# A change to a kernel

A Trainium2 kernel in Tile. Each change is traced through the code before it is run; then its result is given, and at the end why.

## The inputs

From the reference program:

~~~python
kernel_name = 'mk_xattn_seq_d2_seqx_r4_93c8c7'
~~~

The reference program's inputs, by name, type and shape:

~~~text
x: float32 [4, 512, 320]
ctx_768: float32 [4, 1601, 192]
L0_xattn_n1_g: float32 [320]
L0_xattn_n1_b: float32 [320]
L0_xattn_q1: float32 [320, 320]
L0_xattn_k1: float32 [320, 320]
L0_xattn_v1: float32 [320, 320]
L0_xattn_o1_w: float32 [320, 320]
L0_xattn_o1_b: float32 [320]
L0_xattn_n2_g: float32 [320]
L0_xattn_n2_b: float32 [320]
L0_xattn_q2: float32 [320, 320]
L0_xattn_k2: float32 [192, 320]
L0_xattn_v2: float32 [192, 320]
L0_xattn_o2_w: float32 [320, 320]
L0_xattn_o2_b: float32 [320]
L0_xattn_n3_g: float32 [320]
L0_xattn_n3_b: float32 [320]
L0_xattn_ff_w1: float32 [320, 2560]
L0_xattn_ff_b1: float32 [2560]
L0_xattn_ff_w2: float32 [1280, 320]
L0_xattn_ff_b2: float32 [320]
L1_xattn_n1_g: float32 [320]
L1_xattn_n1_b: float32 [320]
L1_xattn_q1: float32 [320, 320]
L1_xattn_k1: float32 [320, 320]
L1_xattn_v1: float32 [320, 320]
L1_xattn_o1_w: float32 [320, 320]
L1_xattn_o1_b: float32 [320]
L1_xattn_n2_g: float32 [320]
L1_xattn_n2_b: float32 [320]
L1_xattn_q2: float32 [320, 320]
L1_xattn_k2: float32 [192, 320]
L1_xattn_v2: float32 [192, 320]
L1_xattn_o2_w: float32 [320, 320]
L1_xattn_o2_b: float32 [320]
L1_xattn_n3_g: float32 [320]
L1_xattn_n3_b: float32 [320]
L1_xattn_ff_w1: float32 [320, 2560]
L1_xattn_ff_b1: float32 [2560]
L1_xattn_ff_w2: float32 [1280, 320]
L1_xattn_ff_b2: float32 [320]
~~~

## The kernel

This version passes the check below. Parts that the changes do not touch are left out, as marked.

~~~python
from collections import deque
from contextlib import ExitStack
import concourse.bass as bass
import concourse.tile as tile
from concourse import mybir
from concourse.masks import make_identity
from concourse._compat import with_exitstack
F32 = mybir.dt.float32
F32R = mybir.dt.float32r
I32 = mybir.dt.int32
AF = mybir.ActivationFunctionType
ALU = mybir.AluOpType
AX = mybir.AxisListType
PSUM = bass.MemoryType.PSUM
B, N, D = 4, 512, 320
S2, CTX = 1601, 192
H, DH = 20, 16
FF = 4 * D
L = 2
EPS = 1e-5
P = 128
NQ = N // P
W = N // 2
G, HG = 5, 4
GD = HG * DH
SLOT = 32
GT = GD // SLOT
VW = DH + 1
NC2 = (S2 + P - 1) // P
DK = [(0, 0, 112), (1, 112, 112), (2, 224, 96)]
CK = [(0, 0, 96), (1, 96, 96)]
KB = CTX // 32
QT = (NC2 - 1) * 32
TAIL = S2 - 4 * QT
PIECE = 140
HALF = (QT + 32) // 2
NHC = FF // P
AHEAD = 8
PARTS = [(0, 2 * HG), (2 * HG, H)]
FK = [(0, 0, P), (1, P, P)]
REST = D - 2 * P
NAMES = (
    "n1_g n1_b q1 k1 v1 o1_w o1_b n2_g n2_b q2 k2 v2 o2_w o2_b n3_g n3_b ff_w1 ff_b1 ff_w2 ff_b2"
).split()
class Pace:
    def __init__(self):
        self.at = {"PE": 0.0, "ACT": 0.0, "DVE": 0.0}
        self.free = [i * 1e-6 for i in range(8)]
        self.ready = [0.0] * 8
        self.bank_of = {}
        self.tiles = {}
        self.mode = None
        self.opens = {}
    def first(self):
        i = min(range(8), key=lambda i: self.free[i])
        assert self.free[i] < 1e8, self.bank_of
        return i
    def give(self, i, t):
        self.bank_of = {n: k for n, k in self.bank_of.items() if k != i}
        self.bank_of[t.tensor.name] = i
        self.opens[i] = self.free[i]
        self.free[i] = 1e9
    def unread(self, t):
        b = self.bank_of[t.tensor.name]
        self.free[b] = self.ready[b]
    def see(self, r):
        i = r.ins
        kind = type(i).__name__
        banks = {self.bank_of.get(x.bass_ap.tensor.name) for x in list(i.ins) + list(i.outs) if hasattr(x, "bass_ap")}
        banks.discard(None)
        sizes = []
        for x in list(i.outs) + list(i.ins):
            if hasattr(x, "bass_ap"):
                n = 1
                for _, k in list(x.ap)[1:]:
                    n *= k
                sizes.append(n)
        if kind == "InstMatmult":
            (b,) = banks
            mode = tuple(i.tile_size or (P, P))
            if mode != self.mode:
                self.at["PE"] = max([self.at["PE"], *self.tiles.values()]) + 0.25
                self.tiles, self.mode = {}, mode
            pos = tuple(i.tile_position or (0, 0))
            self.at["PE"] = max(self.at["PE"], self.opens.get(b, 0.0) + 0.1)
            one = i.ins[0].dtype == F32R
            cost = max(sizes[0] * (1 if one else 4) / 2280, 0.06)
            self.tiles[pos] = max(self.tiles.get(pos, 0.0), self.at["PE"]) + cost
            self.ready[b] = self.tiles[pos]
            return r
        eng = "ACT" if "Activat" in str(i.engine) else "DVE"
        n = max(sizes)
        cost, more, late = (0.112 + n / 1400, 0.16, 0.1) if eng == "ACT" else (0.065 + n / 960, 0.16, 0.17)
        if eng == "DVE" and not banks:
            cost = 0.13 + n / 5900 if "Transpose" in kind else 0.18 + n / 960
        start = max([self.at[eng]] + [self.ready[b] + late for b in banks])
        self.at[eng] = start + cost
        for b in banks:
            self.free[b] = start + cost + more
        return r
def slices(n, k):
    out, at = [], 0
    for i in range(k):
        w = n // k + (i < n % k)
        out.append((at, w))
        at += w
    return out
@with_exitstack
def kernel_body(ctx: ExitStack, tc: tile.TileContext, x, context, ws, out):
    nc = tc.nc
    dma = nc.sync.dma_start
    const = ctx.enter_context(tc.tile_pool(name="const", bufs=1))
    wpool = ctx.enter_context(tc.tile_pool(name="weights", bufs=1))
    one = ctx.enter_context(tc.tile_pool(name="one", bufs=1))
    two = ctx.enter_context(tc.tile_pool(name="two", bufs=2))
    three = ctx.enter_context(tc.tile_pool(name="three", bufs=3))
    dram = ctx.enter_context(tc.tile_pool(name="dram", bufs=1, space=bass.MemoryType.DRAM))
    ps = ctx.enter_context(tc.tile_pool(name="ps", bufs=1, space=PSUM))
    pace_of = Pace()
    see = pace_of.see
    def bank(name, shape=(P, 512)):
        i = pace_of.first()
        t = ps.tile(list(shape), F32, tag=f"bank{i}", name=name)
        pace_of.give(i, t)
        return t
    ctx.enter_context(tc.manual_schedule())
    ident = const.tile([P, P], F32, name="ident")
    make_identity(nc, ident)
    mvs = [const.tile([P, 6, 2], F32, name=f"mv{i}") for i in range(2)]
    for mv in mvs:
        nc.gpsimd.memset(mv[:, NQ:], 1.0)
    columns_of = const.tile([P, NC2 * H * VW + SLOT - VW], F32, name="vals")
    nc.gpsimd.memset(columns_of, 1.0)
    vals = columns_of[:, : NC2 * H * VW].rearrange("p (c h w) -> p c h w", h=H, w=VW)
    nmax = [const.tile([P, (HG + 1) * NQ], F32, name=f"nmax{i}") for i in range(2)]
    for nm in nmax:
        nc.gpsimd.memset(nm[:, HG * NQ :], 0.0)
    kbuf = [const.tile([P, 4 * QT + P], F32, name=f"kT{i}") for i in range(4)]
    qbuf = [const.tile([P, 2, 2, N // 2], F32, name=f"q{i}") for i in range(5)]
    mrows = [const.tile([P, N], F32, name=f"m{i}") for i in range(2)]
    for m in mrows:
        nc.gpsimd.memset(m, 0.0)
    units_of = const.tile([P, P], F32, name="units")
# ... lines 144 to 147 left out
    xrows = [const.tile([P, NQ * D + W3 - D], F32, name=f"x{b}") for b in range(B)]
# ... lines 149 to 152 left out
    def load_x(b):
        src = x[b].rearrange("(c p) d -> p c d", p=P)
        def part(t):
            dma(out=xs[b][:, t], in_=src[:, t])
            loaded[b] = clock["round"] if t == NQ - 1 else 1 << 30
        return [lambda t=t: part(t) for t in range(NQ)]
    wself = wpool.tile([P, 9 * D], F32, name="wself")
    wq1, wk1, wv1 = (wself[:, i * 3 * D : (i + 1) * 3 * D].rearrange("p (k d) -> p k d", d=D) for i in range(3))
    wo = wpool.tile([P, 3, D], F32, name="wo")
    w1 = wpool.tile([P, 2, 2 * FF], F32, name="w1")
# ... lines 163 to 167 left out
    w1r = wpool.tile([P, FF], F32, name="w1r")
    w2 = wpool.tile([P, NHC, D], F32, name="w2")
# ... lines 170 to 177 left out
    own = const.tile([P, 7, N], F32, name="pr")
# ... lines 179 to 185 left out
    def half_place():
        these = outs[at_place["kind"]]
        these.rotate(1)
        return these[0]
    def place():
        these = places[at_place["kind"]]
        at_place["i"] = (at_place["i"] + 1) % len(these)
        return these[at_place["i"]]
    b1 = wpool.tile([P, 2 * NHC], F32, name="b1")
    brow = [wpool.tile([P, D], F32, name=f"brow{i}") for i in range(2)]
    lng = [wpool.tile([P, 3], F32, name=f"lng{i}") for i in range(3)]
    lnb = [wpool.tile([P, 3], F32, name=f"lnb{i}") for i in range(3)]
    loads = deque()
    def now(fs):
        for f in fs:
            f()
    def load_rows(t, w, chunks):
        return [lambda k=k, at=at, n=n: dma(out=t[:n, k, :], in_=w[at : at + n, :]) for k, at, n in chunks]
    def load_columns(t, v, chunks):
        with nc.allow_non_contiguous_dma(reason="a vector's elements go to partitions"):
            for k, at, n in chunks:
                dma(out=t[:n, k : k + 1], in_=v[at : at + n].rearrange("(p o) -> p o", o=1))
    def load_row(t, v):
        dma(out=t, in_=v.rearrange("(o d) -> o d", o=1).to_broadcast([P, D]))
    def load_bias(l, i):
        if i > 2:
            l, i = l + 1, i - 3
        if l < L:
            load_row(brow[(3 * l + i) % 2], ws[l][("o1_b", "o2_b", "ff_b2")[i]])
    def load_norm(l, i):
        for t, v in ((lng[i], ws[l][f"n{i + 1}_g"]), (lnb[i], ws[l][f"n{i + 1}_b"])):
            load_columns(t, v, FK if i == 2 else DK)
            if i == 2:
                for half in range(2):
                    load_columns(t[half * REST :], v, [(2, 2 * P, REST)])
    def load_self(l):
        return [lambda: load_norm(l, 0)] + [
            f for t, n in ((wq1, "q1"), (wk1, "k1"), (wv1, "v1")) for f in load_rows(t, ws[l][n], DK)
        ]
    def load_out(l, name):
        return load_rows(wo, ws[l][name], DK)
    def load_cross(l):
        def quarter(t, n, i):
            dma(out=t[i * 32 : (i + 1) * 32], in_=ws[l][n].rearrange("(k p) d -> p k d", p=32))
        return (
            [lambda: load_norm(l, 1)]
            + load_rows(wq2, ws[l]["q2"], DK)
            + load_rows(wv2, ws[l]["v2"], CK)
            + [lambda t=t, n=n, i=i: quarter(t, n, i) for t, n in ((wk_q, "k2"), (wv_q, "v2")) for i in range(4)]
        )
    def load_ff(l):
        def small():
            load_norm(l, 2)
            with nc.allow_non_contiguous_dma(reason="a vector's elements go to partitions"):
                dma(out=b1, in_=ws[l]["ff_b1"].rearrange("(c p) -> p c", p=P))
        return [small]
    def load_first(l):
        def last_rows(half):
            dma(
                out=w1r[half * REST : (half + 1) * REST, :],
                in_=ws[l]["ff_w1"][2 * P :, half * FF : (half + 1) * FF],
            )
# ... lines 248 to 283 left out
        for kind in ("self", "cross"):
# ... lines 285 to 289 left out
    at = 0
# ... lines 291 to 297 left out
        u.before = attn[i - 1] if i else None
        u.m = (i % (2 * B * G)) % (B * G)
        u.early = u.cross and u.m == 0
# ... lines 301 to 310 left out
    clock = {"round": 0, "credit": 0.0, "lights": 0, "slots": 0, "tiles": None, "beside": True}
    ALIKE = ("project", "early", "proj", "values")
    LIGHT = 0.01
    stage = [0] * B
    start = {"on": True}
    def step_bank(shape, name):
        return bank(name, shape)
    def warm(n):
        ps = step_bank([P, 512], "wps")
        for _ in range(n):
            see(nc.tensor.matmul(ps[:, : 4 * P], lhsT=ident, rhs=fill, start=True, stop=True))
        pace_of.unread(ps)
    def yes():
        return True
    def add(chain, cost, f, due, ready=yes, soon=yes):
        chains[chain].append((cost if isinstance(cost, tuple) else (cost,), due, ready, soon, f))
    def late_by(n):
        if clock["tiles"] is None or sum(chains[n][0][0]) < 0.1:
            return 0
        return 0 if (n in ALIKE) == clock["tiles"] else 3
    def pick(heavy=True):
        heads = [
            (q[0][1] + late_by(n), n)
            for n, q in chains.items()
            if q and (heavy or sum(q[0][0]) < 0.1) and q[0][2]() and q[0][3]() and (q[0][0][0] != LIGHT or clock["lights"] > 0 and (clock["beside"] or q[0][1] <= clock["round"] + 0))
        ]
        return min(heads)[1] if heads else None
    def run(chain):
        costs, _, ready, _, f = chains[chain].popleft()
        assert ready(), chain
        f()
        clock["credit"] -= sum(costs)
    def pace():
        todo = []
        for q in chains.values():
            due = 1 << 30
            for costs, d, *_ in reversed(q):
                due = min(due, d)
                todo.append((due, sum(costs)))
        most = total = 0.0
        for due, cost in sorted(todo):
            total += cost
            most = max(most, total / max(1, due - clock["round"]))
        return most
    def next_cost():
        name = pick()
        return None if name is None else sum(chains[name][0][0])
    def tick():
        clock["round"] += 1
        clock["credit"] = max(-2.0, min(4.0, clock["credit"] + pace()))
    def steps(beside, lights=1):
        tick()
        clock["lights"], clock["slots"] = lights, 4
        clock["tiles"] = True if beside is None else None
        done = 0
        clock["beside"] = beside is not None
        heavy = True
        while True:
            name = pick(heavy)
            if name is None:
                break
            cost = sum(chains[name][0][0])
            if cost >= 0.1:
                share = (2.2, 1.1) if beside else (9.0, 9.0) if beside is False else (0.5, 0.75, 1.5)
                least = cost * share[done] if done < len(share) else 3.0
                if clock["credit"] < (3.0 if beside is False else least):
                    if beside is not None:
                        break
                    heavy = False
                    continue
                done += 1
                clock["beside"] = True
                if clock["tiles"] is not None:
# ... lines 384 to 390 left out
    def until(test, name):
        while not test():
            assert chains[name], name
            run(name)
    def guess_root(var, a=None):
        a, h, y = (
            a if i == 0 and a is not None else two.tile([P, 3, 3], F32, tag=f"root{i}", name=f"root{i}")[:, :, :2]
            for i in range(3)
        )
        z = two.tile([P, 6], F32, tag="root3", name="root3").rearrange("p (a b) -> p a b", b=2)
# ... lines 401 to 404 left out
        ))
        see(nc.vector.tensor_scalar(y.bitcast(I32), z.bitcast(I32), -1, 0x5F3759DF, ALU.mult, ALU.add))
        eng = nc.vector if start["on"] else nc.gpsimd
        eng.tensor_scalar(h, a, -0.5, None, ALU.mult)
        return h, y, z
    def better_root(h, y, z):
        eng = nc.vector if start["on"] else nc.gpsimd
        eng.tensor_tensor(z, y, y, ALU.mult)
        eng.tensor_tensor(z, z, h, ALU.mult)
        if start["on"]:
            eng.scalar_tensor_tensor(y, z, 1.5, y, ALU.add, ALU.mult)
            return
        eng.tensor_scalar(z, z, 1.5, None, ALU.add)
        eng.tensor_tensor(y, y, z, ALU.mult)
    hn_used = []
    readers = []
    def may_overwrite():
        return len(readers) < 2 or readers[-2]()
    def add_norm(l, b, i, put, done, due):
        xb = xs[b]
        s = {}
        def stats(t):
            if t == 0:
                hn_used.append(b)
                mvs.reverse()
                s["mv"] = mvs[0]
            if t == 0:
                s["plain"] = start["on"]
            if s["plain"]:
                st = three.tile([P, 6], F32, tag="st6", name="st6")
                see(nc.vector.bn_stats(st, xb[:, t, :]))
                see(nc.vector.bn_aggr(s["mv"][:, t, :], st))
                return
            if t == 0:
                s["st"] = two.tile([P, NQ, 6], F32, tag="st24", name="st24")
            see(nc.vector.bn_stats(s["st"][:, t, :], xb[:, t, :]))
        def join():
            s["round"] = -1
            if s["plain"]:
                return
            st, mv = s["st"], s["mv"]
            apart = two.tile([P, NQ], F32, tag="apart", name="apart")
            mean, var = mv[:, :NQ, 0], mv[:, :NQ, 1]
            nc.gpsimd.tensor_tensor(apart, st[:, :, 1], st[:, :, 4], ALU.subtract)
            nc.gpsimd.tensor_tensor(mean, st[:, :, 1], st[:, :, 4], ALU.add)
            nc.gpsimd.tensor_tensor(var, st[:, :, 2], st[:, :, 5], ALU.add)
            nc.gpsimd.tensor_tensor(apart, apart, apart, ALU.mult)
            nc.gpsimd.tensor_scalar(mean, mean, 0.5, None, ALU.mult)
            nc.gpsimd.tensor_scalar(apart, apart, 0.25, None, ALU.mult)
            nc.gpsimd.tensor_scalar(var, var, 1.0 / D, None, ALU.mult)
            nc.gpsimd.tensor_tensor(var, var, apart, ALU.add)
            s["a"] = two.tile([P, 3, 3], F32, tag="root0", name="root0")[:, :, :2]
            nc.gpsimd.tensor_scalar(s["a"], mv[:, :, 1], EPS, None, ALU.add)
            s["round"] = clock["round"]
        def root(step):
            if step == 0:
                s["root"] = guess_root(s["mv"][:, :, 1]) if s["plain"] else guess_root(None, s["a"])
                s["rstd"] = [s["root"][1][:, t // 2, t % 2 : t % 2 + 1] for t in range(NQ)]
            for _ in range(step + 1):
                better_root(*s["root"])
            s["round"] = clock["round"]
        first = i < 2 and b == 0 or i == 0 and (b == 1 or l == 0)
        groups_of = DK if i < 2 else FK + [(2, 2 * P, REST)]
        def normalise(t):
            if t == 0:
                s["turned"] = one.tile([P, 11 * NQ * SLOT], F32, tag="hn", name="hn")
            if first:
                to = s["turned"][:, t * D : (t + 1) * D]
            else:
                s["row"] = one.tile([P, D], F32, tag="row", name="row")
                to = s["row"]
            see(nc.vector.tensor_scalar(
                to, xb[:, t, :], s["mv"][:, t, 0:1], s["rstd"][t], ALU.subtract, ALU.mult,
            ))
            if first and not start["on"]:
                nc.gpsimd.tensor_tensor(xb[:, t, :], xb[:, t, :], brow[(3 * l + i) % 2], ALU.add)
            s["round"] = clock["round"]
        def turn_squares(t):
            blocks = s["turned"].rearrange("p (b t r) -> p b t r", t=NQ, r=SLOT)
            for k, at, n in groups_of:
                nb = (n + SLOT - 1) // SLOT
                see(nc.vector.transpose(
                    blocks[:, 4 * k : 4 * k + nb, t, :],
                    s["row"][:, at : at + nb * SLOT].rearrange("p (b r) -> p b r", r=SLOT),
                ))
            nc.gpsimd.tensor_tensor(xb[:, t, :], xb[:, t, :], brow[(3 * l + i) % 2], ALU.add)
            s["round"] = clock["round"]
        def send(j):
            if j == 0:
                s["hT"] = two.tile([P, 3, N], F32, tag="hT", name="hT")
                readers.append(done)
            nk = sum(n > j * SLOT for _, _, n in groups_of)
            for a in range(P // SLOT):
                rows = slice(a * SLOT, (a + 1) * SLOT)
                to = slice(j * SLOT, (j + 1) * SLOT)
                blocks = s["turned"].rearrange("p (b w) -> p b w", w=P)
                dma(out=s["hT"][to, :nk, a * P : (a + 1) * P], in_=blocks[rows, j : j + 4 * nk - 3 : 4, :])
                if i == 2 and j < 2:
                    to = slice(REST + j * SLOT, REST + (j + 1) * SLOT)
                    dma(out=s["hT"][to, 2, a * P : (a + 1) * P], in_=blocks[rows, 8 + j, :])
            if j == 3:
                hn_used.pop()
            s["round"] = clock["round"]
        def scale(k, n):
            n += REST if n == REST else 0
            hT = s["hT"][:n, k, :]
            see(nc.scalar.activation(hT, hT, AF.Identity, bias=lnb[i][:n, k : k + 1], scale=lng[i][:n, k : k + 1]))
            if k == 2:
                put(s["hT"])
        def turn(k, at, n):
            if k == 0:
                s["hT"] = two.tile([P, 3, N], F32, tag="hT", name="hT")
                readers.append(done)
            ps = step_bank([P, N], "hps")
            tokens = ps.rearrange("p (a t r) -> p t a r", t=NQ, r=SLOT)
            for t in range(NQ):
                see(nc.tensor.transpose(tokens[:n, t], s["turned"][:, t * D + at : t * D + at + n], ident))
            if k == 1 and start["on"]:
                see(nc.vector.tensor_scalar(
                    s["hT"][:n, k, :], ps[:n, :],
                    lng[i][:n, k : k + 1], lnb[i][:n, k : k + 1], ALU.mult, ALU.add,
                ))
            else:
                see(nc.scalar.activation(
                    s["hT"][:n, k, :], ps[:n, :], AF.Identity,
                    bias=lnb[i][:n, k : k + 1], scale=lng[i][:n, k : k + 1],
                ))
            if k == 2:
                hn_used.pop()
                put(s["hT"])
        for t in range(NQ):
            add(
                "norm", LIGHT, lambda t=t: stats(t), due - 28 + t,
                (lambda: stage[b] == 3 * l + i and not hn_used and b in loaded) if t == 0 else yes,
                (lambda: b == 0 or clock["round"] >= loaded[b] + 5) if t == 0 else yes,
            )
        add("norm", 0.0, join, due - 24)
        for step in range(2):
            add(
                "norm", 0.0 if step else LIGHT, lambda step=step: root(step), due - 24 + step, yes,
                lambda: clock["round"] > s["round"],
            )
        for t in range(NQ):
            add(
                "norm", LIGHT, lambda t=t: normalise(t), due - 20 + t, yes,
                (lambda: clock["round"] >= s["round"] + 1) if t == 0 else yes,
            )
            if not first:
                add("norm", LIGHT, lambda t=t: turn_squares(t), due - 20 + t)
        if first:
            for k, at, n in groups_of:
                add(
                    "norm", 0.58, lambda k=k, at=at, n=n: turn(k, at, n), due - 6 + 2 * k,
                    may_overwrite if k == 0 else yes, lambda: clock["round"] >= s["round"] + 1,
                )
            return
        for j in range(0, 4, 2):
            add(
                "norm", 0.0, lambda j=j: (send(j), send(j + 1)), due - 15 + j,
                may_overwrite if j == 0 else yes,
                lambda j=j: clock["round"] >= s["round"] + (1 if j == 0 else 0),
            )
        rest = 6 if i < 2 else 20 if b == 0 else 4
        for order, (k, _, n) in enumerate(groups_of):
            add(
                "norm", LIGHT, lambda k=k, n=n: scale(k, n), due - 6 + 2 * order, yes,
                lambda: clock["round"] >= s["round"] + rest,
            )
    CGRP = [(c0, min(2, NC2 - c0)) for c0 in range(0, NC2, 2)]
    ctx_in = {}
    def load_context(b, i):
        c0, n = CGRP[i]
        t = ctx_room[i % 2]
        rows = min(S2, (c0 + n) * P) - c0 * P
        full = rows // P
        if full:
            dma(
                out=t[:, :full, :],
                in_=context[b, c0 * P : (c0 + full) * P, :].rearrange("(c p) d -> p c d", p=P),
            )
        if rows % P:
            see(nc.vector.memset(t[rows % P // SLOT * SLOT :, full, :], 0.0))
            dma(out=t[: rows % P, full, :], in_=context[b, (c0 + full) * P : S2, :])
        ctx_in[b, i] = t, clock["round"]
    saved = [dram.tile([P, KB, QT + 32], F32, name=f"ctxT{b}") for b in range(B)]
    saved_tail = [dram.tile([CK[0][2], 2, TAIL], F32, name=f"tail{b}") for b in range(B)]
    outs_of = [dram.tile([G, P, N], F32, name=f"outs{b}") for b in range(B)]
    one_over = [dram.tile([H, N], F32, name=f"over{b}") for b in range(B)]
    def add_context(l, b, put, due, free):
        s = {}
        def tiles():
            s["cT"] = one.tile([P, KB, QT + 32], F32, tag="ctxT", name="ctxT")
            s["tail"] = one.tile([CK[0][2], 2, TAIL], F32, tag="tail", name="tail")
        def later(n):
            return lambda: clock["round"] >= s["round"] + n
        def load(k):
            if k == 0:
                tiles()
                dma(out=s["tail"], in_=saved_tail[b])
            dma(out=s["cT"][:, k : k + 2, :], in_=saved[b][:, k : k + 2, :])
            s["round"] = clock["round"]
        def save(k):
            dma(out=saved[b][:, k, :], in_=s["cT"][:, k, :])
            s["round"] = clock["round"]
        if l:
            for k in range(0, KB, 2):
                add("context", 0.0, lambda k=k: load(k), due - 14 + k, free if k == 0 else yes, later(2) if k else yes)
            add("context", 0.0, lambda: put(s), due - 2, yes, later(4))
            return
        def turn(i):
            if i == 0:
                tiles()
            c0, n = CGRP[i]
            t, _ = ctx_in.pop((b, i))
            for c in range(n):
                at = (c0 + c) * 32
                see(nc.vector.transpose(s["cT"][:, :, at : at + 32], t[:, c, :]))
            if i + 2 < len(CGRP):
                load_context(b, i + 2)
            if i + 1 == len(CGRP):
                s["last"] = t
        def tail():
            ps = step_bank([P, 2, P], "cps")
            for k, at, w in CK:
                see(nc.tensor.transpose(ps[:w, k, :TAIL], s["last"][:TAIL, 0, at : at + w], ident[:TAIL, :TAIL]))
            w = CK[0][2]
            see(nc.scalar.copy(s["tail"], ps[:w, :, :TAIL]))
            s["round"] = clock["round"]
            put(s)
        for i in range(len(CGRP)):
            add(
                "context", LIGHT, lambda i=i: turn(i), due - 2 * (len(CGRP) - i), free if i == 0 else yes,
                lambda i=i: clock["round"] >= ctx_in[b, i][1] + 4,
            )
        add("context", 0.3, tail, due)
        add("context", 0.0, lambda: dma(out=saved_tail[b], in_=s["tail"]), due, yes, later(2))
        for k in range(KB):
            add("context", 0.0, lambda k=k: save(k), due, yes, later(2))
    def lead(u):
        if u.i == 0:
            return 0
        return units[u.i - (AHEAD - 1 if u.early else 2 if u.m == 0 else 1)].start
    def tiles_of(n):
        return [(f, min(SLOT, n - f)) for f in range(0, n, SLOT)]
    held = {"open": 0}
    def split(x, high):
        eng = nc.vector if start["on"] else nc.gpsimd
        eng.tensor_scalar(high.bitcast(F32R), x, 1.0, None, ALU.mult)
        eng.tensor_tensor(x, x, high, ALU.subtract)
    def rows_of(t, s):
        return t.rearrange("(r s) n -> s r n", s=2)[s]
# ... lines 656 to 658 left out
    def room(kind):
        n = asked[kind] - 2
        return n < 0 or len(sent[kind]) > n and clock["round"] >= sent[kind][n] + 3
    def empty(kind, left):
        while len(groups[kind]) > left:
            g = groups[kind].popleft()
            while g:
                g.popleft()()
    def stages(kind="stage"):
        empty(kind, 1)
        asked[kind] += 1
        if kind == "kstage":
            kstage.reverse()
            return kstage[0]
        if start["on"]:
            t = mine[6 - asked[kind]].rearrange("p (e n) -> p e n", e=2)
        else:
            t = two.tile([P, 2, N // 2], F32, tag="stage", name="stage")
        return [t[:, e] for e in range(2)] + [t]
    def slots_soon(us, fs, name, kind="stage"):
        fs = list(fs)
        done = fs.pop()
        def last():
            done()
            sent[kind].append(clock["round"])
            for u in us:
                setattr(u, name, -9 if start["on"] else clock["round"])
        group = deque(fs + [last])
        groups[kind].append(group)
        for u in us:
            u.slots.append(group)
        if start["on"]:
            empty(kind, 0)
        for _ in tuple(group):
            add("slots", 0.0, lambda: group and group.popleft()(), clock["round"] + 3, yes, ready_at(clock["round"] + 2))
    def ready_at(r):
        return lambda: clock["slots"] > 0 and clock["round"] >= r
    def add_proj(u):
        wq, wk = wq2 if u.cross else wq1, wk1
        chain = "early" if u.early else "proj"
        due = lead(u) - (6 if u.cross else 10)
        keys_due, apart = (
# ... lines 701 to 711 left out
        first = units[u.i - u.g]
        if u.g == 0:
            last = units[u.before.i - u.before.g] if u.before else None
            def free():
                return last is None or last.made["kv" if last.cross else "k"] == G and last.vmade[1] == last.nch
            if u.cross and not u.early:
                add_context(u.l, u.b, lambda s: u.own.update(kv=s["cT"], tail=s["tail"]), keys_due - 3 * apart - 2, free)
            def hold_context():
                until(lambda: "kv" in u.own, "context")
                u.kvT = u.own["kv"]
            def hold():
                until(lambda: "h" in u.own, "norm")
                u.hT = u.own["h"]
                if not u.cross:
                    u.kvT = u.own["h"]
# ... lines 727 to 753 left out
            def move(i):
                queue = (nc.sync, nc.scalar)[i] if start["on"] else nc.sync
                rows = both[i * GD : (i + 1) * GD].rearrange("r e (o n) -> r o (e n)", o=1)
                queue.dma_start(
                    out=u.qbuf[:, i].rearrange("p e n -> p (e n)"),
                    in_=rows.to_broadcast([GD, 2, N]),
                )
# ... lines 761 to 778 left out
            def move(i):
                queue = (nc.sync, nc.scalar)[i] if start["on"] else nc.sync
                queue.dma_start(
                    out=u.kT[:, u.k0 + i * w : u.k0 + (i + 1) * w],
                    in_=both[i * GD : (i + 1) * GD],
                )
# ... lines 785 to 815 left out
            def move(v, at, n, where, tail):
                part = both[where : where + GD, :, :, :n]
                if tail:
                    to = v.kT[:, 4 * QT :].rearrange("p (a w) -> p a w", a=4)
                    dma(out=to, in_=part[:, :, :, QT - at :])
                    return
                full = v.kT[:, : 4 * QT].rearrange("p (a w) -> p a w", a=4)
                w = min(n, QT - at)
                dma(out=full[:, :, at : at + w], in_=part[:, :, :, :w])
# ... lines 825 to 834 left out
        def unread():
            return u.n < 4 or u.early or attn[u.n - 4].scored == attn[u.n - 4].nch
        def free():
            return all(v.other is None or v.other.scored == v.other.nch for v in mates or [u])
        def add_queries():
            if u.g == 0 and u.cross:
                add(chain, 0.0, hold, due - 4, yes, lambda: "h" in u.own)
            for part in range(parts):
                add(chain, (0.05 + 0.427 / parts,) * 3, lambda part=part: queries(part), units[u.i - 4].start if u.early else due - 2, unread)
# ... lines 844 to 897 left out
            def free(c, user=user):
                return u.kvT is not None and (user is None or user.valued > min(c, user.nch - 1))
# ... lines 900 to 909 left out
    def max_pairs(u):
        full = u.nkeys // 512
        rest = u.nkeys - full * 512
# ... lines 913 to 915 left out
        u.pm = two.tile([P, NQ, HG, ns], F32, tag="pm", name="pm") if ns > 1 else None
        def passes(heads, outs, t, keys):
            def one_pass(e):
                for j, out in zip(heads, outs):
                    rows = slice(j * SLOT, (j + 1) * SLOT)
                    see(nc.tensor.matmul(
                        out,
                        lhsT=u.q[rows, t // 2, e, t % 2 * P : (t % 2 + 1) * P].bitcast(F32R),
                        rhs=u.kT[rows, keys].bitcast(F32R),
                        start=(e == 0),
                        stop=(e == 1),
                    ))
            return [lambda e=e: one_pass(e) for e in range(2)]
        def full_two(heads, t, s):
            pss = [bank("sps") for _ in heads]
            if ns == 1:
                to = u.nm.rearrange("p (j t) -> p j t", t=NQ)[:, :, t]
            else:
                to = u.pm[:, t, :, s]
            def reduce():
                for j, ps in zip(heads, pss):
                    see(nc.vector.tensor_reduce(to[:, j : j + 1], ps, AX.X, ALU.max, negate=(ns == 1)))
            keys = slice(u.k0 + s * 512, u.k0 + (s + 1) * 512)
            return passes(heads, pss, t, keys), reduce
# ... lines 940 to 949 left out
            def reduce():
                for j, ps in zip(heads, pss):
                    see(nc.vector.tensor_reduce(
                        u.pm[:, :, j, full], ps[:, : NQ * w].rearrange("p (t w) -> p t w", w=w), AX.X, ALU.max
                    ))
# ... lines 955 to 963 left out
    def max_reduce(u):
        if u.pm is not None:
            see(nc.vector.tensor_reduce(
                u.nm.rearrange("p (j t) -> p t j", t=NQ), u.pm, AX.X, ALU.max, negate=True
            ))
    def max_end(u):
        room = two.tile([P, SLOT + 2 * NQ], F32, tag="nm2", name="nm2")
        both = room[:, :SLOT]
        turned = two.tile([P, SLOT], F32, tag="turned", name="turned")
# ... lines 973 to 978 left out
        to = u.mrow.rearrange("(n s) (t i r) -> s i n t r", s=DH, t=NQ, r=SLOT)[0]
# ... lines 980 to 982 left out
    def add_finish(u):
        now = clock["round"]
        def turn():
            dma(out=outs_of[u.b][u.g], in_=u.o)
            if u.g == G - 1:
                divide()
        def divide():
            s = {"round": clock["round"]}
            room = one.tile([P, N], F32, tag="oturn", name="oturn")
            w = N // 4
            rows = outs_of[u.b].rearrange("g (j s) n -> (g j) s n", s=SLOT)
            def then(n, f, cost=0.0, ready=yes):
                def g():
                    f()
                    s["round"] = clock["round"]
                add("over", cost, g, now - 20, ready, lambda: clock["round"] >= s["round"] + n)
            def load(k, at, n):
                if k == 0:
                    held["open"] += 1
                    s["aT"] = one.tile([P, 3, N], F32, tag="aT", name="aT")
                dma(out=s["aT"][:n, k, :], in_=rows[at // DH : (at + n) // DH, :DH, :])
            def times(k, n):
                nc.gpsimd.tensor_tensor(s["aT"][:n, k, :], s["aT"][:n, k, :], room[:n], ALU.mult)
            def spread(k, at, n):
                dma(
                    out=room[:n],
                    in_=one_over[u.b][at // DH : (at + n) // DH].rearrange("h (o n) -> h o n", o=1).to_broadcast(
                        [n // DH, DH, N]
                    ),
                )
# ... lines 1013 to 1036 left out
        def end(aT):
            now = clock["round"]
            apart = (u.nch, u.nch // 2) if u.m < B * G - 1 else (1, 0)
            for t in range(NQ):
                for part in range(2):
                    add(
                        "project", (0.317,) * 3, lambda t=t, part=part: project(aT, t, part),
                        now + 6 + apart[0] * t + apart[1] * part, yes, lambda: clock["round"] >= now + 3,
                    )
            add("project", 0.0, done, now + 6 + u.nch * NQ)
        def done():
            held["open"] -= 1
            after(u)
        add("divide", 0.0, turn, now - 20, yes, lambda: clock["round"] >= now + 3)
    late = []
    def flush():
        for f in late:
            f()
        late.clear()
    def round_of(scores, maxima, turn=False):
        todo = [f() for f in scores] + [f() for f in maxima]
        order = []
        for k, (passes, _) in enumerate(todo):
            at = 2 if turn and k >= len(scores) else 0
            for f in passes:
                order.append((at, k, len(order), f))
                at += 1 if len(passes) == 8 or len(passes) == 5 and f is not passes[-1] else 2
        for *_, f in sorted(order, key=lambda x: x[:3]):
            f()
        for _, then in todo:
            then()
    def main(u, give, nxt):
# ... lines 1069 to 1071 left out
        def score(n, j):
            h, cs = u.parts[n]
            r = min(P, u.nkeys - cs[0] * P)
            rows = slice(j * SLOT, (j + 1) * SLOT)
            st = bank("st")
            if h is None:
                rhs = [u.q[rows, :, e] for e in range(2)]
                less = u.mrow[rows, :]
                to = [st[:r, :]]
                whole = st[:r, :]
            else:
                rhs = [u.q[rows, h, e] for e in range(2)]
                less = u.mrow[rows, h * W : (h + 1) * W].rearrange("p (o n) -> p o n", o=1).to_broadcast([SLOT, 2, W])
                to = [st[:r, i * W : (i + 1) * W] for i in range(2)]
                whole = st[:r, :].rearrange("p (o n) -> p o n", o=2)
            def product(e, i):
                at = u.k0 + u.cols[cs[i]]
                see(nc.tensor.matmul(
                    to[i], lhsT=u.kT[rows, at : at + r].bitcast(F32R), rhs=rhs[e].bitcast(F32R), start=(e == 0 and i == 0), stop=False
                ))
            def less_maximum():
                see(nc.tensor.matmul(
                    whole,
                    lhsT=units_of[rows, :r].bitcast(F32R),
                    rhs=less.bitcast(F32R),
                    start=False,
                    stop=True,
                ))
            def exponential():
                p = place()
                see(nc.scalar.activation(p[:r], st[:r], AF.Exp))
                pr[n, j] = p
            return [lambda e=e, i=i: product(e, i) for e in range(2) for i in range(len(cs))] + [less_maximum], exponential
        last = nxt is None or nxt.kind == "ff"
        def values(n):
            h, cs = u.parts[n]
# ... lines 1108 to 1113 left out
            for i, c in enumerate(cs):
                for j in range(HG):
                    head = (c * H + u.g * HG + j) * VW
                    see(nc.tensor.matmul(
                        ps[j * SLOT : (j + 1) * SLOT, :w],
                        lhsT=columns_of[:r, head : head + SLOT],
# ... lines 1120 to 1127 left out
            if n == 0:
                u.o = three.tile([P, N], F32, tag="o", name="o")
            to, ps = u.o[:, at : at + w], ps[:, :w]
            if cs[0] == 0:
                see((nc.vector.tensor_copy if last else nc.scalar.copy)(to, ps))
            elif last:
                see(nc.vector.tensor_tensor(to, ps, to, ALU.add))
            else:
                vo = place() if h is None else half_place()
                see(nc.scalar.copy(vo, ps))
                nc.gpsimd.tensor_tensor(to, to, vo, ALU.add)
            if n == len(u.parts) - 1:
                add_finish(u)
        for c in range(u.nch):
# ... lines 1142 to 1152 left out
            u.scored = c + 1
            if extra:
                round_of([], extra[0])
            flush()
            late.append(lambda c=c: values(c))
            steps(None, 1 if extra or c == u.nch - 1 else 3)
            for i, e in enumerate(extra[1:]):
                if i and next_cost() is not None:
                    run(pick())
                round_of([], e)
            if not last and c == u.nch - 3:
                max_reduce(nxt)
                max_end(nxt)
            if loads:
                loads.popleft()()
    ff_read = []
    norms = deque(u for u in units if u.g == 0)
    def add_norms(i):
        while norms and norms[0].i <= i + ((2 if norms[0].b else 4) if norms[0].kind == "ff" else AHEAD + 1 if norms[0].early else 6):
            u = norms.popleft()
            if u.kind == "ff":
                add_norm(u.l, u.b, 2, lambda t, u=u: setattr(u, "hT", t), lambda u=u: u in ff_read, u.start - (4 if u.b else 50))
            else:
                def done(u=u):
                    return u.made["q"] == G and (u.cross or u.made["k"] == G and u.vmade[1] == u.nch)
                due = lead(u) - 10
                add_norm(u.l, u.b, int(u.cross), lambda t, u=u: u.own.update(h=t), done, due)
    def ff_main(u, give, nxt):
        done = 0
        def beside(room, n):
            nonlocal done
            if room:
                for extra in give(done, True)[1]:
                    round_of([], extra)
            done += n
            if done == u.steps - 1 and nxt is not None and nxt.kind != "ff":
                max_reduce(nxt)
                max_end(nxt)
            steps(True)
            for _ in range(n - 1):
                steps(False)
        hc = one.tile([P, 5, N], F32, tag="ctxT", name="hid")
        hid = [hc[:, i, :] for i in range(5)]
        def full(c, pss, ahead):
            for i, ps in enumerate(pss):
                for k, at, n in FK:
                    see(nc.tensor.matmul(
                        ps,
                        lhsT=w1[:, k, i * FF + c * P : i * FF + (c + 1) * P],
                        rhs=u.hT[:, k, :].rearrange("p (a t r) -> p t a r", t=NQ, r=SLOT),
                        start=ahead and k == 0,
                        stop=not ahead and k == 1,
                    ))
        def rests(c, pss, ahead):
            for e in range(2):
                for i, ps in enumerate(pss[e]):
                    rows = slice(i * REST, (i + 1) * REST)
                    see(nc.tensor.matmul(
                        ps,
                        lhsT=w1r[rows, (c + e) * P : (c + e + 1) * P],
                        rhs=u.hT[rows, 2, :].rearrange("p (a t r) -> p t a r", t=NQ, r=SLOT),
                        start=ahead,
                        stop=not ahead,
                    ))
        def gate(c, pss):
            gl = mine[5 + c % 2]
            see(nc.scalar.activation(gl, pss[1], AF.Gelu, bias=b1[:, NHC + c : NHC + c + 1]))
            if c >= len(hid):
                hid.append(mine[c - 5])
            see(nc.vector.scalar_tensor_tensor(hid[c], pss[0], b1[:, c : c + 1], gl, ALU.add, ALU.mult))
        def banks():
            return [[bank("fps"), bank("fps")] for e in range(2)]
        pss = None
        for c in range(0, NHC, 2):
# ... lines 1227 to 1230 left out
            for e in range(2):
                if e or ahead:
                    beside(ahead and not e, 2)
                full(c + e, pss[e], not ahead)
# ... lines 1235 to 1240 left out
            for e in range(2):
                gate(c + e, these[e])
        ff_read.append(u)
        for t in range(NQ):
            ps = bank("yps")
            for c in range(NHC):
                see(nc.tensor.matmul(
                    ps[:, :D],
                    lhsT=hid[c][:, t * P : (t + 1) * P],
# ... lines 1250 to 1254 left out
            if u.l == L - 1:
                dma(out=out[u.b, t * P : (t + 1) * P, :], in_=xs[u.b][:, t, :])
            beside(True, 1)
        after(u)
    EARLY = 7
    def before(u):
        if u.kind == "cross" and u.g == 1 and u.b + 1 < B or u.kind == "self" and u.m == EARLY - 2:
            b = u.b + 1 if u.cross else 0
            if u.l == 0:
                load_context(b, 0)
                load_context(b, 1)
        if u.kind == "ff" and u.b == 0 and u.l + 1 < L:
            loads.extend(load_self(u.l + 1))
        if u.kind == "cross" and u.m == B * G - 1:
            loads.extend(load_first(u.l))
        if u.kind == "self" and u.m == EARLY:
            add_context(u.l, 0, lambda s: units[u.i - u.m + B * G].own.update(kv=s["cT"], tail=s["tail"]), u.start + 36, yes)
    def after(u):
        stage[u.b] += 1
        if u.b == B - 1:
            load_bias(u.l, ("self", "cross", "ff").index(u.kind) + 2)
            if u.kind == "self":
                loads.extend(load_out(u.l, "o2_w"))
            if u.kind == "cross" and u.l + 1 < L:
                loads.extend(load_out(u.l + 1, "o1_w"))
            if u.l + 1 < L:
                if u.kind == "ff":
                    loads.extend(load_cross(u.l + 1))
                    loads.extend(load_ff(u.l + 1))
    def left(v):
        return sum(map(len, v.pairs))
    def at_hand(v):
        return not (v.qwhen is None or v.kwhen is None) and clock["round"] >= max(v.qwhen, v.kwhen) + 3
    def at_once(v):
        chain = "early" if v.early else "proj"
        until(lambda: v.q is not None and v.keyed, chain)
        for group in v.slots:
            while group:
                group.popleft()()
# ... lines 1294 to 1355 left out
    first = units[0]
    first.pairs = max_pairs(first)
# ... lines 1358 to 1372 left out
    for _ in range(4):
# ... lines 1374 to 1393 left out
_INS = ["x", "ctx_768"] + [f"L{l}_xattn_{n}" for l in range(L) for n in NAMES]
def kernel(**inputs):
# ... lines 1396 to 1402 left out
    for name in _INS:
        a = _np.ascontiguousarray(inputs[name])
        arrays[f"in_{name}_dram"] = a
        args[name] = nc.dram_tensor(
            f"in_{name}_dram", a.shape, _mybir.dt.from_np(a.dtype), kind="ExternalInput"
        ).ap()
    y = nc.dram_tensor("out_0_dram", (B, N, D), F32, kind="ExternalOutput").ap()
# ... lines 1410 to 1415 left out
~~~

## The check

Each version is built for the chip and then run in the instruction-level simulator with its race detector on. The run must end, and the outputs must be finite and agree with the reference within bounds. A version can fail by a data race, a semaphore race, a deadlock, NaN or inf, wrong values, a read of memory that it has not written, or a refusal by the build. The simulator fills memory that was never written with NaN and refuses most reads of bytes that still belong to an earlier tile. Tile gives a tile its slot at its first write; tiles of one tag take their slots in the order in which the code first writes them, while other ready work may be reordered; a deadlock over slots is found when the kernel is built. The race detector takes semaphore waits and drains, with what follows from them, as order. Queue order serves between TensorE's matmuls and transposes, except in the row-tile case below; on another engine it does not order a compute instruction's write after an earlier compute instruction's read, whatever the distance. It also counts as data races, when nothing orders them, two engines on one PSUM bank and 32-partition quadrant, reads included; two matmuls from different row tiles of one tiling mode into one bank and quadrant; and two Pool instructions in which different Q7 cores both read or both write the same 16 partitions, the cores being counted from each operand's start partition. A wait on an engine's compute instruction covers its earlier compute instructions. Most reads of SBUF or PSUM bytes last written under another tensor's name are refused, padding included.

## Change 1, to the kernel above

~~~diff
--- before.py
+++ after.py
@@ -463,7 +463,7 @@
             for _ in range(step + 1):
                 better_root(*s["root"])
             s["round"] = clock["round"]
-        first = i < 2 and b == 0 or i == 0 and (b == 1 or l == 0)
+        first = not (i == 0 and b == 0 and l > 0)
         groups_of = DK if i < 2 else FK + [(2, 2 * P, REST)]
         def normalise(t):
             if t == 0:
@@ -489,21 +489,24 @@
                 ))
             nc.gpsimd.tensor_tensor(xb[:, t, :], xb[:, t, :], brow[(3 * l + i) % 2], ALU.add)
             s["round"] = clock["round"]
-        def send(j):
-            if j == 0:
-                s["hT"] = two.tile([P, 3, N], F32, tag="hT", name="hT")
-                readers.append(done)
-            nk = sum(n > j * SLOT for _, _, n in groups_of)
+        def send():
+            to = columns[b].rearrange("b p a w -> a p b w")
+            blocks = s["turned"].rearrange("p (b w) -> p b w", w=P)
+            nb = 11 if i < 2 else 10
             for a in range(P // SLOT):
-                rows = slice(a * SLOT, (a + 1) * SLOT)
-                to = slice(j * SLOT, (j + 1) * SLOT)
-                blocks = s["turned"].rearrange("p (b w) -> p b w", w=P)
-                dma(out=s["hT"][to, :nk, a * P : (a + 1) * P], in_=blocks[rows, j : j + 4 * nk - 3 : 4, :])
-                if i == 2 and j < 2:
-                    to = slice(REST + j * SLOT, REST + (j + 1) * SLOT)
-                    dma(out=s["hT"][to, 2, a * P : (a + 1) * P], in_=blocks[rows, 8 + j, :])
-            if j == 3:
-                hn_used.pop()
+                dma(out=to[a, :, :nb, :], in_=blocks[a * SLOT : (a + 1) * SLOT, :nb, :])
+            hn_used.pop()
+            s["round"] = clock["round"]
+        def receive():
+            s["hT"] = two.tile([P, 3, N], F32, tag="hT", name="hT")
+            readers.append(done)
+            rows = columns[b].rearrange("b p a w -> (b p) (a w)")
+            dma(out=s["hT"][:, :2, :], in_=rows[: 2 * P].rearrange("(k p) w -> p k w", p=P))
+            if i < 2:
+                dma(out=s["hT"][: 3 * SLOT, 2, :], in_=rows[2 * P : 2 * P + 3 * SLOT])
+            else:
+                for to in range(0, 2 * REST, REST):
+                    dma(out=s["hT"][to : to + REST, 2, :], in_=rows[2 * P : 2 * P + REST])
             s["round"] = clock["round"]
         def scale(k, n):
             n += REST if n == REST else 0
@@ -558,17 +561,12 @@
                     may_overwrite if k == 0 else yes, lambda: clock["round"] >= s["round"] + 1,
                 )
             return
-        for j in range(0, 4, 2):
-            add(
-                "norm", 0.0, lambda j=j: (send(j), send(j + 1)), due - 15 + j,
-                may_overwrite if j == 0 else yes,
-                lambda j=j: clock["round"] >= s["round"] + (1 if j == 0 else 0),
-            )
-        rest = 6 if i < 2 else 20 if b == 0 else 4
+        add("norm", 0.0, send, due - 15, yes, lambda: clock["round"] >= s["round"] + 1)
+        add("norm", 0.0, receive, due - 14, may_overwrite, lambda: clock["round"] >= s["round"] + 2)
         for order, (k, _, n) in enumerate(groups_of):
             add(
                 "norm", LIGHT, lambda k=k, n=n: scale(k, n), due - 6 + 2 * order, yes,
-                lambda: clock["round"] >= s["round"] + rest,
+                lambda: clock["round"] >= s["round"] + 3,
             )
     CGRP = [(c0, min(2, NC2 - c0)) for c0 in range(0, NC2, 2)]
     ctx_in = {}
@@ -589,6 +587,7 @@
     saved = [dram.tile([P, KB, QT + 32], F32, name=f"ctxT{b}") for b in range(B)]
     saved_tail = [dram.tile([CK[0][2], 2, TAIL], F32, name=f"tail{b}") for b in range(B)]
     outs_of = [dram.tile([G, P, N], F32, name=f"outs{b}") for b in range(B)]
+    columns = [dram.tile([12, SLOT, P // SLOT, P], F32, name=f"columns{b}") for b in range(B)]
     one_over = [dram.tile([H, N], F32, name=f"over{b}") for b in range(B)]
     def add_context(l, b, put, due, free):
         s = {}
@@ -1168,10 +1167,10 @@
     ff_read = []
     norms = deque(u for u in units if u.g == 0)
     def add_norms(i):
-        while norms and norms[0].i <= i + ((2 if norms[0].b else 4) if norms[0].kind == "ff" else AHEAD + 1 if norms[0].early else 6):
+        while norms and norms[0].i <= i + (2 if norms[0].kind == "ff" else AHEAD + 1 if norms[0].early else 6):
             u = norms.popleft()
             if u.kind == "ff":
-                add_norm(u.l, u.b, 2, lambda t, u=u: setattr(u, "hT", t), lambda u=u: u in ff_read, u.start - (4 if u.b else 50))
+                add_norm(u.l, u.b, 2, lambda t, u=u: setattr(u, "hT", t), lambda u=u: u in ff_read, u.start - 4)
             else:
                 def done(u=u):
                     return u.made["q"] == G and (u.cross or u.made["k"] == G and u.vmade[1] == u.nch)
~~~

### Trace

1. Hunks in order.
 - `first` becomes `not (i == 0 and b == 0 and l > 0)`. It selects the `turn` path (PE transposes from tag "hn" into a PSUM bank, then tag "hT") or the square-transpose path.
 - `send(j)` is replaced by `send()`, which writes new DRAM tile `columns[b]`, and `receive()`, which reads it into "hT".
 - The queued `send` pairs become one `send`, one `receive`; the `scale` delay becomes 3 rounds.
 - `columns` is declared: B DRAM tiles of [12, 32, 4, 128] F32.
 - `add_norms`: the feed-forward norm is queued 2 units ahead for every b, and is due at `u.start - 4`.

2. Values of `first` by hand, with B = 4 and L = 2. Before: `i < 2 and b == 0 or i == 0 and (b == 1 or l == 0)`.
 - i = 2: before, always False. After: `not (False)` = True, for all b and both l.
 - i = 1: before, True only for b = 0. After, True for all b.
 - i = 0, l = 0: True both ways. i = 0, l = 1: before True for b = 0, 1; after, False for b = 0 and True for b = 1, 2, 3.
 So the send/receive path serves one norm only (l = 1, i = 0, b = 0), and every feed-forward norm moves to `turn`.

3. The new DRAM path, for that one norm. `blocks` is "p (b w)" with w = 128. "hn" has 11 * 4 * 32 = 1408 columns, so 11 blocks. `to = columns[b].rearrange("b p a w -> a p b w")`, so `to[a, :, :11, :]` is [32, 11, 128], and `blocks[a * 32 : (a + 1) * 32, :11, :]` is [32, 11, 128]. Shapes agree. The square transposes write blocks 0-3 (k = 0, nb = 4), 4-7 (k = 1, nb = 4), 8-10 (k = 2, nb = 3), so all 11 are written before being sent. The source slices reach 112 + 128 = 240 and 224 + 96 = 320, inside the row of D = 320.

4. `receive`: rows of "(b p) (a w)" number 12 * 32 = 384, each 512 wide. Rows 0-255 go as (k p) with p = 128 to `hT[:, :2, :]`; blocks 0-7 hold them. Rows 256-351 are blocks 8-10 and go to `hT[: 96, 2, :]`. Block 11 is never written and never read. Columns (a w) with w = (t r) give the (a t r) token order of the old `dma(out=s["hT"][to, :nk, a * P : (a + 1) * P], ...)`. SBUF partitions come from dim 0 of each access. The write and the read go through one DRAM tile name, whose accesses Tile tracks, so the read waits on the four writes. As the Trainium skill's DMA page says, queue placement would not order them, but completion semaphores do, and Tile generates those. Nothing goes wrong on this path.

5. `hn_used.pop()` now occurs in `send`, once per norm; the `turn` path pops at k == 2. `readers.append(done)` moves to `receive`, guarded by `may_overwrite` as its ready condition. The first write of "hT" is now in `receive`, still after that guard. Balanced.

6. Bias addition: under `first and not start["on"]`, `normalise` adds `brow` itself, and otherwise `turn_squares` adds it. The newly first norms (i = 1 with b > 0, i = 2) run past the start, so each token slice gets its bias once. In `normalise`, `to = s["turned"][:, t * D : (t + 1) * D]` reaches 4 * 320 = 1280, inside 1408. This closes too.

7. Now the feed-forward norm on the `turn` path. `groups_of = DK if i < 2 else FK + [(2, 2 * P, REST)]` gives (0, 0, 128), (1, 128, 128), (2, 256, 64), since REST = 320 - 256 = 64.
 - k = 0: a new "hT" tile [128, 3, 512] is taken; transposes put 128 rows in a bank; the activation writes `s["hT"][:128, 0, :]`.
 - k = 1: writes `s["hT"][:128, 1, :]`.
 - k = 2: transposes `turned[:, t * 320 + 256 : t * 320 + 320]` to `tokens[:64, t]`; the activation writes `s["hT"][:64, 2, :]`, then `put(s["hT"])`.
 Token order is (a t r) through `tokens`, which matches the reader's rearrange. Question: who writes partitions 64-127 of plane 2?

8. The readers. In `rests`, `for i, ps in enumerate(pss[e])`: `rows = slice(i * REST, (i + 1) * REST)`, `rhs=u.hT[rows, 2, :]`. `banks()` gives two banks per e, so i = 0 reads partitions 0-63 and i = 1 reads 64-127. The weights match: `last_rows(half)` loads the REST rows of `ff_w1` to partitions `half * REST` of `w1r`, so the second half needs a second copy of features 256-319 at partitions 64-127.

9. The removed block produced exactly that copy: `if i == 2 and j < 2: to = slice(REST + j * SLOT, ...)` with a dma into `hT[to, 2, ...]`. Its replacement in `receive`, `for to in range(0, 2 * REST, REST)`, also makes it. But step 2 shows i = 2 never reaches `receive`: `if first: ... return` leaves before it is queued. `scale` with `n += REST if n == REST else 0` is also skipped. `turn` is printed whole and has no such widening: its `n` stays 64, and `put` is called in the same call.

10. Could another write fill them? `put` for i = 2 is `setattr(u, "hT", t)`, which writes no memory. The lines left out of `ff_main` lie around the calls of `rests` in the chunk loop and around the y products; nothing printed writes hT there, and on the printed lines the tile goes straight from `turn` to `rests`. The tile is a new one of tag "hT" in pool `two`. In its slot, plane 2 partitions 64-95 were last written by an earlier attention norm (n = 96 in DK), under another tile; partitions 96-127 of plane 2 are written by no attention norm at all, since both `turn` and `receive` stop at 96. So the matmul for i = 1 reads 32 partitions that belong to an earlier tile and 32 never written.

11. Does anything stop the kernel sooner? `turn` for i = 2 costs 0.58 each and takes one bank via `step_bank`, as the cross norms do. Legality: a 128 x 64 transpose into one bank with ident is ordinary. Norm order: with +2, ff b = 0 is queued two units early, its ready test is `stage[0] == 2`, met long before; ff b = 3 comes before self b = 0 of layer 1 in `norms`, and `may_overwrite` refers to the norm two back, already read. No cycle appears. Layer 0's attention norms take `turn` with DK, whose planes match the sizes their readers use (112, 112, 96). So the first faulty access is in the first feed-forward unit of layer 0.

12. Weighing. The DRAM bounce closes. The fault is certain on every schedule: `rests` with i = 1 reads `hT[64:128, 2, :]`, and `turn` only writes `[:64]`. The bytes are partly an earlier tile's, which the simulator refuses, and partly unwritten, filled with NaN. The refusal comes at the read, ahead of NaN being noticed in a result. Forecast: it fails with a read of stale or unwritten memory.

Verdict before the run: it reads memory that it has not written, or goes out of bounds (chance of passing: 3 in 100).

### Result

The version read memory that it had not written, or went out of bounds.

~~~text
RuntimeError: Attempt to read data for sbuf tensor hT_24999 (id: 333) accessed memory that's potentially conflicting with
  - hT_14780 (line 519, id: 255)
~~~

## Trying a fix

Steps 7 to 10 found it. hT_24999 is a feed-forward norm's tile; hT_14780, named with line 519, is an earlier holder of its slot. A repair must write the second copy at partitions 64-127 of plane 2; `turn` alone holds the scaled rows before `put`.

~~~diff
--- before.py
+++ after.py
@@ -535,4 +535,6 @@
             if k == 2:
                 hn_used.pop()
+                if i == 2:
+                    dma(out=s["hT"][REST : 2 * REST, 2, :], in_=s["hT"][:REST, 2, :])
                 put(s["hT"])
         for t in range(NQ):
~~~

The DMA copies all 512 columns of the 64 scaled rows, in the same token order, so both row groups of `rests` read written bytes. Tile makes it wait for the activation and makes the matmuls wait for it. No tile or bank is added. The remaining risk is a fault hidden so far, in the later feed-forward queueing, the bank count or the DRAM path of layer 1, which this run had perhaps not reached. Chance of passing: 85 in 100.

The patched version passed the check.

The pass confirms that one copy of `s["hT"][:REST, 2, :]` before `put` supplies the missing half. It proves no hunk of the change alone, and the patched version was not run on a chip. The patch cures the fault and keeps the change. With it, the matmuls on the second row group also wait for a DMA. The `else` branch of `receive` is left unreachable and could go.

## Why change 1 failed

The deciding rule comes from the check as stated: most reads of bytes last written under another tile's name are refused, and memory never written holds NaN. Before the change, `send` protected `rests`: under `if i == 2 and j < 2` it sent features 256 to 319 a second time, to `slice(REST + j * SLOT, REST + (j + 1) * SLOT)`. The message names no instruction. The patch does nothing but write `s["hT"][REST : 2 * REST, 2, :]` for i = 2, and with it the check passes, so the refused bytes lie there; on the printed lines only `rests` with i = 1 reads them in a feed-forward unit.

By the code, a chip would multiply the leftover bytes by the second half of `w1r` and produce wrong feed-forward values (not run).

The trace in hindsight. The forecast was right. Steps 8 and 9 decided it, and step 10 foresaw the earlier tile's bytes, which the message bears out.

Step 6 is false where it lists "the newly first norms (i = 1 with b > 0, i = 2)": i = 0 with l = 1 and b = 2, 3 also turn from False to True, as the values in step 2 imply. It is also false that `turn_squares` adds the bias in every other case: when `first` and `start["on"]` both hold, `normalise` does not add it and `turn_squares` is not queued. That the newly first norms run past the start rests on left-out lines, since no printed line turns `start["on"]` off. Step 10 leaned on left-out lines of `ff_main` not writing hT.

To carry over. When a condition moves a case from one code path to another, list every region the old path wrote for that case, extra copies included, and check that the new path writes each one its readers use, here `hT[64:128, 2, :]` for `rests`.
